# A change to a kernel

A Trainium2 kernel in Tile. Each change is traced through the code before it is run; then its result is given, and at the end why.

## The inputs

From the reference program:

~~~python
kernel_name = 'mk_sandwich_d1_jaxref_r4_da72ca'
_drawn_inputs = setup_inputs
def setup_inputs(seed: int=0):
    np.random.seed(seed)
    _w = jnp.asarray
    def _L0_attn_setup():
        import jax, jax.numpy as jnp
        import numpy as np
        DIM = 256
        DIM_HEAD = 64
        HEADS = DIM // DIM_HEAD
        B, N = (2, 512)
        LN_EPS = 1e-05
        RMS_EPS = 1e-08
        def _rmsnorm(x, gamma):
            d = x.shape[-1]
            norm = jnp.linalg.norm(x, axis=-1, keepdims=True) * d ** (-0.5)
            return x / jnp.maximum(norm, RMS_EPS) * gamma
        def _layernorm(x, gamma, beta):
            mu = jnp.mean(x, axis=-1, keepdims=True)
            var = jnp.var(x, axis=-1, keepdims=True)
            return (x - mu) * jax.lax.rsqrt(var + LN_EPS) * gamma + beta
        key = jax.random.key(seed)
        ks = jax.random.split(key, 8)
        s = DIM ** (-0.5)
        return {'x': jax.random.normal(ks[0], (B, N, DIM), dtype=jnp.float32), 'ln_gamma': jnp.ones((DIM,), jnp.float32), 'ln_beta': jnp.zeros((DIM,), jnp.float32), 'q_gamma': jnp.ones((DIM_HEAD,), jnp.float32), 'k_gamma': jnp.ones((DIM_HEAD,), jnp.float32), 'w_q': jax.random.normal(ks[1], (DIM, DIM), jnp.float32) * s, 'w_k': jax.random.normal(ks[2], (DIM, DIM), jnp.float32) * s, 'w_v': jax.random.normal(ks[3], (DIM, DIM), jnp.float32) * s, 'w_o': jax.random.normal(ks[4], (DIM, DIM), jnp.float32) * s, 'b_o': jnp.zeros((DIM,), jnp.float32)}
    _L0_attn_in = _L0_attn_setup()
    def _L0_ffn_setup():
        import jax, jax.numpy as jnp
        import numpy as np
        B, S, H, E = (2, 2048, 256, 8)
        SCALE = 0.5
        key = jax.random.key(seed)
        k1, k2 = jax.random.split(key)
        x = jax.random.normal(k1, (B, S, H), dtype=jnp.float32)
        gate_w = jax.random.normal(k2, (E, H), dtype=jnp.float32) * 0.02
        coeff = SCALE * (1.0 + 0.05 * jnp.arange(E, dtype=jnp.float32))
        expert_w = coeff[:, None, None] * jnp.eye(H, dtype=jnp.float32)
        return {'x': x, 'gate_w': gate_w, 'expert_w': expert_w}
    _L0_ffn_in = _L0_ffn_setup()
    _d = {'L0_attn_x': _L0_attn_in['x'], 'L0_attn_ln_gamma': _L0_attn_in['ln_gamma'], 'L0_attn_ln_beta': _L0_attn_in['ln_beta'], 'L0_attn_q_gamma': _L0_attn_in['q_gamma'], 'L0_attn_k_gamma': _L0_attn_in['k_gamma'], 'L0_attn_w_q': _L0_attn_in['w_q'], 'L0_attn_w_k': _L0_attn_in['w_k'], 'L0_attn_w_v': _L0_attn_in['w_v'], 'L0_attn_w_o': _L0_attn_in['w_o'], 'L0_attn_b_o': _L0_attn_in['b_o'], 'L0_ffn_gate_w': _L0_ffn_in['gate_w'], 'L0_ffn_expert_w': _L0_ffn_in['expert_w']}
    _x0 = _d['L0_attn_x']
    _d['L0_attn_x'] = jax.random.normal(jax.random.fold_in(jax.random.key(seed), 1), (2, 2048, 256), dtype=_x0.dtype)
    del _x0
    return _d
def setup_inputs(seed=0):
    import zlib
    import numpy as np
    out = dict(_drawn_inputs(seed))
    spreads = {'L0_attn_ln_gamma': (1.0, 0.2),
     'L0_attn_ln_beta': (0.0, 0.1),
     'L0_attn_q_gamma': (1.0, 0.2),
     'L0_attn_k_gamma': (1.0, 0.2),
     'L0_attn_b_o': (0.0, 0.1)}
    factors = {}
    for name, (base, spread) in spreads.items():
        noise = np.random.default_rng([zlib.crc32(name.encode()), seed]).standard_normal(out[name].shape)
        drawn = base * np.exp(spread * noise) if base else spread * noise
        out[name] = jnp.asarray(drawn.astype(out[name].dtype))
    for name, factor in factors.items():
        out[name] = (out[name] * factor).astype(out[name].dtype)
    return out
~~~

## The kernel

This version passes the check below. Parts that the changes do not touch are left out, as marked.

~~~python
# ... lines 1 to 4 stand in the diff
from concourse.masks import make_identity, make_upper_triangular
from concourse._compat import with_exitstack
F32 = mybir.dt.float32
I32 = mybir.dt.int32
U32 = mybir.dt.uint32
AF = mybir.ActivationFunctionType
ALU = mybir.AluOpType
AX = mybir.AxisListType
# ... lines 13 to 32 left out
):
    nc = tc.nc
    P = 128
    B, N, D = x.shape
    E = gate_w.shape[0]
    DH = q_gamma.shape[0]
    H = D // DH
    NCH = D // P
    NT = N // P
    NTT = B * NT
    KB = 512
    NKB = N // KB
    QT4 = KB // P
    XG = 4
    HP = P // DH
    const = ctx.enter_context(tc.tile_pool(name="const", bufs=1))
# ... lines 49 to 52 left out
    def load_x(g, pool, tag="xg", bufs=2):
# ... lines 54 to 77 left out
    early = ctx.enter_context(ExitStack())
    raw = early.enter_context(tc.tile_pool(name="raw_w", bufs=2))
# ... lines 80 to 97 left out
    bo = const.tile([P, D], F32, tag="bo", name="bo")
# ... lines 99 to 110 left out
    nc.scalar.activation(bound, gmx2, AF.Sqrt, scale=float(DH))
# ... lines 112 to 117 left out
    def turn_weight(w, pt, dst):
# ... lines 119 to 123 left out
        nc.vector.tensor_copy(dst, pt.rearrange("p (i o) c -> p i (o c)", i=NCH))
    psum_w = early.enter_context(
        tc.tile_pool(name="psum_w", bufs=2, space=bass.MemoryType.PSUM)
    )
    for i, (w, name) in enumerate(((wq_raw, "pt_wq"), (wk_raw, "pt_wk"))):
        pt = psum_w.tile([P, KB // P, P], F32, tag="ps_w", name=name)
        turn_weight(w, pt, wqkT[:, :, i, :])
    early.close()
# ... lines 132 to 137 left out
    def choose(small, pg, t, pick=None):
# ... lines 139 to 144 left out
        if pick is None:
# ... lines 146 to 148 left out
    def bounded_path():
        psum = path.enter_context(
            tc.tile_pool(name="psum_b", bufs=1, space=bass.MemoryType.PSUM)
# ... lines 152 to 155 left out
        small = path.enter_context(tc.tile_pool(name="small_b", bufs=8))
        kv = path.enter_context(tc.tile_pool(name="kv", bufs=2))
        path.enter_context(
            tc.manual_schedule(
                engines={
                    mybir.EngineType.PE,
                    mybir.EngineType.DVE,
# ... lines 163 to 167 left out
        wk = path.enter_context(tc.tile_pool(name="wk", bufs=2))
        route = path.enter_context(tc.tile_pool(name="route", bufs=1))
        dram = path.enter_context(
            tc.tile_pool(name="dram", bufs=1, space=bass.MemoryType.DRAM)
# ... lines 172 to 174 left out
        before = route.tile([P, P], F32, tag="before", name="before")
# ... lines 176 to 181 left out
        def turn_values():
            turn_weight(wv_raw, four(ps_m("pt_wv")), wvT)
            yield
        def turn_rest():
            nc.gpsimd.tensor_scalar(g_q8, g_q, DH**-0.5, None, ALU.mult)
            yield
            turn_weight(wo_raw, four(ps_m("pt_wo")), woT)
            turn_gate(four(ps_m("pt_gate")))
            yield
        def tables():
            make_upper_triangular(nc, before, 1.0, diag=False)
            nc.gpsimd.memset(allones, 1.0)
            for r, step, per_partition in ((col, 1, 0), (col128, P, 0), (token, P, 1)):
                nc.gpsimd.iota(
                    r,
                    [[step, r.shape[-1]]],
                    base=0,
                    channel_multiplier=per_partition,
                    allow_small_or_imprecise_dtypes=True,
                )
            yield
        def ps_m(name):
# ... lines 204 to 209 stand in the diff
            nc.vector.tensor_scalar(t[:, :n], src, scale, shift, ALU.mult, op)
            nc.gpsimd.tensor_tensor(dst, t[:, :n], mhalf[:, :n], ALU.pow)
        def moments(src, name):
            st = small.tile([P, nc.vector.BN_STATS_DIM], F32, tag="st", name=f"st_{name}")
# ... lines 214 to 218 left out
        def norm(src, name, shift=None):
            mv, rs = moments(src, name)
            if shift is None:
                shift = small.tile([P, 1], F32, tag="shift", name=f"shift_{name}")
            if attending:
# ... lines 224 to 231 stand in the diff
        def norm_on_act(dst, src, name):
            a = small.tile([P, 4], F32, tag="onact", name=f"onact_{name}")
            total, less, square, sd = (a[:, i : i + 1] for i in range(4))
            nc.scalar.activation(dst, src, AF.Copy, accum_out=total)
            nc.scalar.activation(less, total, AF.Copy, scale=-1.0 / D)
# ... lines 237 to 244 stand in the diff
        class Batch:
            def __init__(self, b):
                self.b = b
                self.QT = [None] * NKB
# ... lines 249 to 251 left out
        def project(bt, t):
            n = f"{bt.b}_{t}"
            src = x_tile(bt.b * NT + t)
            mv, rs = moments(src, f"a{n}")
            rsqrt(rs, mv[:, 1:2], 1.0 + LN_EPS, LN_EPS * LN_EPS, ALU.add)
            yield
            xn = wk.tile([P, D], F32, tag="xn", name=f"xn_{n}")
            nc.vector.tensor_scalar(xn, src, mv[:, 0:1], rs, ALU.subtract, ALU.mult)
            yield
            pt = ps_m(f"pt_x{n}")
# ... lines 262 to 265 left out
            xnT = wk.tile([P, NCH, P], F32, tag="xnT", name=f"xnT_{n}")
            for c in range(NCH):
                nc.scalar.activation(
                    xnT[:, c, :],
                    pt[:, c * P : (c + 1) * P],
                    AF.Identity,
                    bias=b_ln[:, c : c + 1],
                    scale=g_ln[:, c : c + 1],
                )
            yield
            pqk = ps_m(f"pqk{n}")
# ... lines 277 to 284 left out
            pv = ps_m(f"pv{n}")
# ... lines 286 to 293 left out
            qk = wk.tile([P, 2 * D], F32, tag="qk", name=f"qk_{n}", bufs=4)
            nc.scalar.copy(qk, pqk)
            nc.scalar.copy(bt.V[:, t, :], pv[:, :D])
            sq = wk.tile([P, 2 * D], F32, tag="sq", name=f"sq_{n}", bufs=1)
            nc.scalar.activation(sq, qk, AF.Square)
            yield
            ss = small.tile([P, 2 * H], F32, tag="ss", name=f"ss_{n}")
            nc.vector.tensor_reduce(
                ss, sq.rearrange("p (g d) -> p g d", d=DH), AX.X, ALU.add
# ... lines 303 to 305 left out
            yield
# ... lines 307 to 310 left out
            yield
            pt = ps_m(f"pt_qk{n}")
# ... lines 313 to 317 left out
            qb, j = divmod(t, QT4)
            if bt.QT[qb] is None:
                bt.QT[qb] = kv.tile([P, NCH, KB], F32, tag="QT", name=f"QT{n}", bufs=NKB + 1)
            pt3 = pt.rearrange("p (c n) -> p c n", n=P)
            qt = bt.QT[qb][:, :, bass.ts(j, P)]
            nc.scalar.activation(
                bt.KT[:, :, cols], pt3[:, NCH : 2 * NCH, :], AF.Copy, scale=g_k
# ... lines 325 to 327 left out
            else:
                nc.scalar.activation(qt, pt3[:, :NCH, :], AF.Copy, scale=g_q8)
            bt.done.add(t)
            yield
        def expert_weights(e):
            w = load_raw(raw, expert_w[e], f"we_raw{e}")
            yield
            yield
            wt = raw.tile([P, NCH, D], F32, tag="wraw", name=f"weT{e}")
            turn_weight(w, four(ps_m(f"pt_we{e}")), wt)
            for c in range(NCH):
                own = wt[:, c, c * P : (c + 1) * P]
                nc.vector.tensor_tensor(own, own, ident, ALU.add)
            nc.sync.dma_start(out=weTd[e], in_=wt)
            yield
        weD = None
        ring = []
        rows = []
        def more_room():
            for i in range(2):
                acc = wk.tile([P, HP, KB], F32, tag="acc", name=f"rows{i}", bufs=2)
                rows.extend(acc[:, r, i : i + D] for r in range(HP) for i in range(0, KB, D))
            KT = batches[-1].KT
            ring.extend(
# ... lines 352 to 355 left out
        def load_experts():
            nonlocal weD
            v = kv.tile([P, NT, D], F32, tag="V", name="ring")
            ring.extend(v[:, i : i + NCH, :] for i in range(0, NT, NCH))
            xg = wk.tile([P, 6, D], F32, tag="rows", name="rows", bufs=1)
            rows.extend(xg[:, i, :] for i in range(6))
            weD = kv.tile([P, NCH, E, D], F32, tag="KT", name="weD")
            for e in range(E):
                nc.sync.dma_start(out=weD[:, :, e, :], in_=weTd[e])
            yield
# ... lines 366 to 371 stand in the diff
                self.exp = route.tile([P, self.S], I32, tag=f"exp{name}", name=f"exp{name}")
                self.away = route.tile([P, n], F32, tag=f"away{name}", name=f"away{name}")
                rows = dict(x2=n * P, x2n=n * P, fn=self.S * P)
                for k, v in rows.items():
                    setattr(self, k, dram.tile([v, D], F32, tag=k + name, name=k + name))
        def order(gr):
            T, S, n = gr.T, gr.S, gr.name
            ps = ps_m(f"rank{n}")
# ... lines 380 to 382 left out
            rank = ps[:, : T * E].rearrange("p (t e) -> p t e", e=E)
            count = ps[:, P : P + T * E].rearrange("p (t e) -> p t e", e=E)
            def te(name):
                return wk.tile([P, NT, E], F32, tag="te", name=f"{name}{n}", bufs=3)[:, :T, :]
            upto = te("count")
            nc.vector.tensor_copy(upto, count)
            k = 1
            while k < T:
                more = te(f"upto{k}_")
                nc.vector.tensor_copy(more[:, :k, :], upto[:, :k, :])
                nc.vector.tensor_tensor(
                    more[:, k:, :], upto[:, k:, :], upto[:, : T - k, :], ALU.add
# ... lines 395 to 397 left out
            over = wk.tile([P, E, NT], F32, tag="over", name=f"over{n}", bufs=1)[:, :, :T]
# ... lines 399 to 404 left out
            tiles = small.tile([P, E], F32, tag="tiles", name=f"tiles{n}")
            nc.vector.tensor_reduce(tiles, over, AX.X, ALU.add)
            end = tiles
            k = 1
            while k < E:
                more = small.tile([P, E], F32, tag="tiles", name=f"end{k}_{n}")
                nc.vector.tensor_copy(more[:, :k], end[:, :k])
                nc.vector.tensor_tensor(more[:, k:], end[:, k:], end[:, : E - k], ALU.add)
                end = more
                k *= 2
            start = small.tile([P, E], F32, tag="start", name=f"start{n}")
            nc.vector.tensor_tensor(start, end, tiles, ALU.subtract)
            w = te("w")
            nc.vector.tensor_tensor(w, upto, count, ALU.subtract)
            nc.vector.tensor_tensor(w, w, rank, ALU.add)
            nc.vector.scalar_tensor_tensor(
                w, start.unsqueeze(1).to_broadcast([P, T, E]), float(P), w, ALU.mult, ALU.add
# ... lines 422 to 424 left out
            nc.vector.tensor_reduce(pos, w, AX.X, ALU.add)
            nc.vector.tensor_copy(gr.pos, pos)
            yield
            sl = wk.tile([P, NT + E, E - 1], F32, tag="over", name=f"sl{n}", bufs=1)[:, :S, :]
            nc.vector.tensor_tensor(
                sl,
                end[:, : E - 1].unsqueeze(1).to_broadcast([P, S, E - 1]),
                col[:, :S].unsqueeze(2).to_broadcast([P, S, E - 1]),
                ALU.is_le,
            )
            exp = small.tile([P, NT + E], F32, tag="exp", name=f"expf{n}", bufs=1)[:, :S]
            nc.vector.tensor_reduce(exp, sl, AX.X, ALU.add)
            nc.vector.tensor_copy(gr.exp, exp)
            ge = wk.tile([P, NT, NT + E], F32, tag="ge", name=f"ge{n}", bufs=1)[:, :T, : S + 1]
            nc.vector.tensor_tensor(
                ge,
                pos.unsqueeze(2).to_broadcast([P, T, S + 1]),
                col128[:, : S + 1].unsqueeze(1).to_broadcast([P, T, S + 1]),
# ... lines 443 to 445 left out
            nc.vector.tensor_reduce(tile_1, ge, AX.X, ALU.add)
            row = small.tile([P, NT], F32, tag="row", name=f"row{n}", bufs=1)[:, :T]
            nc.vector.tensor_scalar(row, tile_1, -float(P), float(P), ALU.mult, ALU.add)
            nc.vector.tensor_tensor(row, row, pos, ALU.add)
            ids = wk.tile([P, NT, NT + E], F32, tag="ids", name=f"ids{n}", bufs=1)[:, :T, :S]
            nc.vector.tensor_tensor(ids, ge[:, :, :S], ge[:, :, 1:], ALU.subtract)
            nc.vector.tensor_tensor(
                ids, ids, token[:, :T].unsqueeze(2).to_broadcast([P, T, S]), ALU.mult
            )
            inrow = []
            for t in range(0, T, QT4):
                eq = wk.tile([P, 2 * D], F32, tag="qk", name=f"inrow{n}_{t}", bufs=4)
                inrow.append(eq.rearrange("p (t d) -> p t d", d=P))
                nc.vector.tensor_tensor(
                    inrow[-1],
                    row[:, t : t + QT4].unsqueeze(2).to_broadcast([P, QT4, P]),
                    col.unsqueeze(1).to_broadcast([P, QT4, P]),
                    ALU.is_equal,
                )
            yield
            yield
            ps = ps_m(f"src{n}")
            for t in range(T):
                nc.tensor.matmul(
                    ps[:, :S],
                    inrow[t // QT4][:, t % QT4, :],
                    ids[:, t, :],
                    start=(t == 0),
                    stop=(t == T - 1),
                )
            nc.vector.tensor_copy(gr.src, ps[:, :S])
# ... lines 477 to 486 stand in the diff
            n = f"{gr.name}{j}"
            assert ring and rows, "a tile of places with no room"
            w, xg = ring.pop(0), rows.pop(0)
            nc.gpsimd.indirect_dma_start(
                out=xg,
                out_offset=None,
                in_=gr.x2n[:, :],
# ... lines 494 to 499 left out
                engines=[mybir.EngineType.SP],
                min_val=0,
                max_val=E - 1,
            )
# ... lines 504 to 541 stand in the diff
            if attending:
                z = wk.tile([P, 2 * D], F32, tag="fg", name=f"fg{n}")
            else:
                if not free:
                    qt = kv.tile([P, NCH, KB], F32, tag="QT", name=f"fg{n}", bufs=NKB + 1)
                    free.extend(qt[:, c, :] for c in range(NCH))
                z = free.pop(0)
            o, x2 = z[:, :D], z[:, D:]
            nc.gpsimd.indirect_dma_start(
                out=o,
                out_offset=None,
                in_=gr.fn[:, :],
                in_offset=bass.IndirectOffsetOnAxis(ap=gr.pos[:, t : t + 1], axis=0),
                bounds_check=gr.S * P - 1,
# ... lines 556 to 570 stand in the diff
                rows = slice(r * DH, (r + 1) * DH)
                nc.tensor.matmul(
                    pys[:, r, c * D : (c + 1) * D],
                    oT[rows, bass.ts(j, P)],
                    woT[rows, c, :],
# ... lines 576 to 584 stand in the diff
                    rt[:, r * QT4 + j : r * QT4 + j + 1],
                    y,
                    ALU.mult,
                    ALU.add,
                )
                y = z
# ... lines 591 to 636 stand in the diff
                    pg[:, :E],
                    xT[:, c, :],
                    gateT[:, c, :],
# ... lines 640 to 647 stand in the diff
                    queue.append((now, order(gr)))
                    queue.sort(key=lambda q: q[0])
                return
            f = None
            EB = KB // D
# ... lines 653 to 659 stand in the diff
                            nc.tensor.matmul(
                                pes[:, r].rearrange("p e d -> p (e d)"),
                                xT[:, c, :],
                                weD[:, c, e + r * EB : e + (r + 1) * EB, :].rearrange(
                                    "p e d -> p (e d)"
                                ),
# ... lines 666 to 671 stand in the diff
                pe = pes[:, e // EB % HP, e % EB, :]
                if f is None:
                    nc.vector.tensor_scalar(z, pe, pick[:, e : e + 1], None, ALU.mult)
                else:
                    nc.vector.scalar_tensor_tensor(
# ... lines 677 to 702 stand in the diff
            begun.update((g, now) for g in new)
# ... lines 704 to 711 stand in the diff
        steps = [
            (b, qb, c, kc)
            for b in range(B)
            for qb in range(NKB)
# ... lines 716 to 719 left out
        for name, first, n in (("A", 0, NT), ("B", NT, NT - QT4)):
            groups.append(Group(name, n))
            groups[-1].first = first
        queue.append((NT + NT * NKB + 4, load_experts()))
        queue.append((2, turn_values()))
        queue.append((3, turn_rest()))
        queue.append((NT + 4, tables()))
        PAIR = 2
        def fetch(g):
            load_x(g, None)
            yield
        def projected(t):
            return NT + 4 + 3 * t
        for t in range(NT):
            queue.append((projected(t), project(batches[1], t)))
        for g in range(2, NTT // XG):
            last = (g - 1) * XG - 1
            queue.append((last + 1 if last < NT else projected(last - NT) + 1, fetch(g)))
        for e in range(E):
            queue.append((NT + 2 * e, expert_weights(e)))
        queue.sort(key=lambda q: q[0])
        def ready(i):
            b, qb, c, kc = steps[i]
            return batches[b].done.issuperset({kc, *range(qb * QT4, (qb + 1) * QT4)})
        def scores(i):
            b, qb, c, kc = steps[i]
            bt = batches[b]
            s = ps_s(f"s{i}")
            for r in range(HP):
                rows = slice(r * DH, (r + 1) * DH)
                nc.tensor.matmul(
                    s[:, r, :],
                    bt.KT[rows, c, bass.ts(kc, P)],
                    bt.QT[qb][rows, c, :],
                    start=True,
                    stop=True,
                )
            p = wk.tile([P, HP, KB], F32, tag="p", name=f"p{i}", bufs=5)
            nc.scalar.activation(p, s, AF.Exp, bias=nbound)
            return p
        def block_sums(i, acc, rt):
            sm = ps_m(f"sm{i}")
            for r in range(HP):
                for j in range(QT4):
                    nc.tensor.matmul(
                        sm[:, r * QT4 + j : r * QT4 + j + 1],
                        acc[:, r, bass.ts(j, P)],
                        ones,
# ... lines 768 to 775 stand in the diff
            if kc == 0:
                first = p
            elif kc == 1:
                acc = wk.tile([P, HP, KB], F32, tag="acc", name=f"acc{i}", bufs=2)
                nc.vector.tensor_tensor(acc, first, p, ALU.add)
            else:
                nc.vector.tensor_tensor(acc, acc, p, ALU.add)
        def weigh(i, p):
            nonlocal po
            b, qb, c, kc = steps[i]
            if kc == 0:
                po = psum.tile([P, KB], F32, tag="ps_o", name=f"po{i}", bufs=1)
            for r in range(HP):
                h = c * HP + r
                nc.tensor.matmul(
                    po[r * DH : (r + 1) * DH, :],
                    batches[b].V[:, kc, h * DH : (h + 1) * DH],
                    p[:, r, :],
# ... lines 794 to 799 stand in the diff
        now = lead = 0
        while not all(ready(i) for i in range(PAIR)):
            between(now)
            now += 1
# ... lines 804 to 815 stand in the diff
            now += 1
            for i, p in zip(mine, held):
                weigh(i, p)
            held = ahead
            b, qb, c, kc = steps[mine[-1]]
            if kc == NT - 1:
# ... lines 822 to 850 stand in the diff
        )
        raw = path.enter_context(tc.tile_pool(name="raw_g", bufs=2))
        small = path.enter_context(tc.tile_pool(name="small_g", bufs=4))
        gst = path.enter_context(tc.tile_pool(name="gst", bufs=1))
# ... lines 855 to 858 left out
        def ps_s(name):
            return psum.tile([P, KB], F32, tag="ps_s", name=name, bufs=5)
        def ps_t(name):
            return psum.tile([P, KB // P, P], F32, tag="ps_t", name=name, bufs=2)
# ... lines 863 to 867 left out
        def norm_scalars(src, name):
# ... lines 869 to 873 left out
            nc.scalar.activation(sd, mv[:, 1:2], AF.Sqrt, bias=eps)
# ... lines 875 to 877 left out
        def layernorm(dst, src, name):
            mean, rs = norm_scalars(src, name)
            nc.vector.tensor_scalar(dst, src, mean, rs, ALU.subtract, ALU.mult)
        ys = [gst.tile([P, D], F32, tag=f"y{t}", name=f"y{t}") for t in range(NTT)]
        with ExitStack() as attn_ctx:
            kv = attn_ctx.enter_context(tc.tile_pool(name="kv", bufs=1))
            wk = attn_ctx.enter_context(tc.tile_pool(name="wk", bufs=2))
            def project(b):
                QT = kv.tile([P, NCH, N], F32, tag="QT", name=f"QT{b}")
# ... lines 887 to 889 left out
                def norms(t):
                    n = f"{b}_{t}"
                    x1 = wk.tile([P, D], F32, tag="x1", name=f"x1_{n}")
                    layernorm(x1, x_tile(b * NT + t), f"a{n}")
                    xn = wk.tile([P, D], F32, tag="xn", name=f"xn_{n}")
                    layernorm(xn, x1, f"b{n}")
                    xns[t] = xn
                def products(t):
                    n = f"{b}_{t}"
                    xn = xns.pop(t)
# ... lines 900 to 902 left out
                    xnT = wk.tile([P, NCH, P], F32, tag="xnT", name=f"xnT_{n}")
                    for c in range(NCH):
                        nc.scalar.activation(
                            xnT[:, c, :],
                            pt[:, c, :],
                            AF.Identity,
                            bias=b_ln[:, c : c + 1],
                            scale=g_ln[:, c : c + 1],
# ... lines 911 to 930 left out
                    sq = wk.tile([P, 2 * D], F32, tag="sq", name=f"sq_{n}", bufs=1)
                    nc.scalar.activation(sq, pqk, AF.Square)
                    ss = small.tile([P, 2 * H], F32, tag="ss", name=f"ss_{n}")
                    nc.vector.tensor_reduce(
                        ss, sq.rearrange("p (g d) -> p g d", d=DH), AX.X, ALU.add
# ... lines 936 to 980 left out
            def attend(b, QT, KT, V):
                osbs = {}
                def scores(qt, h):
                    n = f"{b}_{qt}_{h}"
                    hp, r0 = divmod(h * DH, P)
                    rows = slice(r0, r0 + DH)
                    banks = []
                    mx4 = small.tile([P, NKB], F32, tag="mx4", name=f"mx4_{n}")
                    for c in range(NKB):
                        s = ps_s(f"s{n}_{c}")
                        nc.tensor.matmul(
                            s,
                            QT[rows, hp, bass.ts(qt, P)],
                            KT[rows, hp, bass.ts(c, KB)],
                            start=True,
                            stop=True,
                        )
                        nc.vector.tensor_reduce(mx4[:, c : c + 1], s, AX.X, ALU.max)
                        banks.append(s)
                    nmx = small.tile([P, 1], F32, tag="nmx", name=f"nmx_{n}")
                    nc.vector.tensor_reduce(nmx, mx4, AX.X, ALU.max, negate=True)
                    p = wk.tile([P, N], F32, tag="p", name=f"p_{n}")
                    sum4 = small.tile([P, NKB], F32, tag="sum4", name=f"sum4_{n}")
                    for c in range(NKB):
                        nc.scalar.activation(
                            p[:, bass.ts(c, KB)],
                            banks[c],
                            AF.Exp,
                            bias=nmx,
                            accum_out=sum4[:, c : c + 1],
                        )
                    return p, sum4
                def values(qt, h, p, sum4):
# ... lines 1014 to 1040 left out
                    rt = small.tile([P, 1], F32, tag="rt", name=f"rt_{n}")
# ... lines 1042 to 1047 left out
                def project_out(qt):
                    n = f"{b}_{qt}"
                    osb = osbs.pop(qt)
                    pt = ps_t(f"pt_o{n}")
                    for c in range(NCH):
                        nc.tensor.transpose(pt[:, c, :], osb[:, c * P : (c + 1) * P], ident)
                    oT = wk.tile([P, NCH, P], F32, tag="oT", name=f"oT_{n}")
                    nc.scalar.copy(oT, pt[:, :NCH, :])
                    py = ps_s(f"py{n}")
                    for c in range(NCH):
                        nc.tensor.matmul(
                            py[:, :D],
                            oT[:, c, :],
                            woT[:, c, :],
                            start=(c == 0),
                            stop=(c == NCH - 1),
                        )
                    nc.vector.tensor_tensor(ys[b * NT + qt], py[:, :D], bo, ALU.add)
                units = [(qt, h) for qt in range(NT) for h in range(H)]
                held = scores(*units[0])
                for i, (qt, h) in enumerate(units):
                    ahead = scores(*units[i + 1]) if i + 1 < len(units) else None
# ... lines 1070 to 1076 left out
        ffn = path.enter_context(tc.tile_pool(name="ffn", bufs=3))
        x2s, x2ns, banks, picks, fs = {}, {}, {}, {}, {}
        def residual(t):
            zn = ffn.tile([P, D], F32, tag="zn", name=f"zn{t}")
            layernorm(zn, ys[t], f"z{t}")
            x2 = ffn.tile([P, D], F32, tag="x2", name=f"x2_{t}", bufs=5)
            nc.gpsimd.tensor_tensor(x2, x_tile(t), zn, ALU.add)
            x2n = ffn.tile([P, D], F32, tag="x2n", name=f"x2n{t}")
            layernorm(x2n, x2, f"y{t}")
            x2s[t], x2ns[t] = x2, x2n
        def experts(t):
# ... lines 1088 to 1090 left out
            xT = ffn.tile([P, NCH, P], F32, tag="xT", name=f"xT{t}")
# ... lines 1092 to 1128 left out
        def finish(t):
            fn = ffn.tile([P, D], F32, tag="fn", name=f"fn{t}")
            layernorm(fn, fs.pop(t), f"f{t}")
            o = ffn.tile([P, D], F32, tag="o", name=f"o{t}")
            nc.gpsimd.tensor_tensor(o, x2s.pop(t), fn, ALU.add)
            nc.sync.dma_start(out=out_f[t * P : (t + 1) * P, :], in_=o)
# ... lines 1135 to 1163 left out
def kernel(**inputs):
# ... lines 1165 to 1170 left out
    arrays, args = {}, []
    for name in _INS:
        a = _np.ascontiguousarray(inputs[name])
        arrays[f"in_{name}_dram"] = a
        args.append(nc.dram_tensor(f"in_{name}_dram", a.shape, _mybir.dt.from_np(a.dtype), kind="ExternalInput").ap())
    for i, (shape, dtype) in enumerate(_OUTS):
        dt = _mybir.dt.from_np(_np.dtype(dtype))
        args.append(nc.dram_tensor(f"out_{i}_dram", shape, dt, kind="ExternalOutput").ap())
# ... lines 1179 to 1183 left out
~~~

## The check

Each version is built for the chip and then run in the instruction-level simulator with its race detector on. The run must end, and the outputs must be finite and agree with the reference within bounds. A version can fail by a data race, a semaphore race, a deadlock, NaN or inf, wrong values, a read of memory that it has not written, or a refusal by the build. The simulator fills memory that was never written with NaN and refuses most reads of bytes that still belong to an earlier tile. Tile gives a tile its slot at its first write; tiles of one tag take their slots in the order in which the code first writes them, while other ready work may be reordered; a deadlock over slots is found when the kernel is built.

## Change 1, to the kernel above

~~~diff
--- before.py
+++ after.py
@@ -1,4 +1,5 @@
 from contextlib import ExitStack
+from typing import NamedTuple
 import concourse.bass as bass
 import concourse.tile as tile
 from concourse import mybir
@@ -204,6 +205,16 @@
             return psum.tile([P, KB], F32, tag="ps_m", name=name, bufs=3)
         def ps_s(name):
             return psum.tile([P, HP, KB], F32, tag="ps_s", name=name, bufs=2)
+        class Next(NamedTuple):
+            engine: str
+            cost: float
+            wait: float = 0.2
+            take: str = ""
+            give: str = ""
+            later: bool = False
+        then = Next
+        def later(*args, **kw):
+            return Next(*args, later=True, **kw)
         def rsqrt(dst, src, scale, shift, op):
             n = src.shape[-1]
             t = small.tile([P, 2 * H], F32, tag="rs_t", name="rs_t")
@@ -224,8 +235,10 @@
                 rsqrt(rs, mv[:, 1:2], 1.0, LN_EPS, ALU.add)
                 nc.gpsimd.tensor_scalar(shift, mv[:, 0:1], rs, -1.0, ALU.mult, ALU.mult)
             else:
+                yield then("ACT", 0.2)
                 sd = small.tile([P, 1], F32, tag="sd", name=f"sd_{name}")
                 nc.scalar.activation(sd, mv[:, 1:2], AF.Sqrt, bias=eps)
+                yield then("DVE", 0.4)
                 nc.vector.reciprocal(rs, sd)
                 nc.vector.tensor_scalar(shift, mv[:, 0:1], rs, -1.0, ALU.mult, ALU.mult)
             return rs, shift
@@ -237,8 +250,10 @@
             sq = wk.tile([P, 2 * D], F32, tag="sq", name=f"sq_{name}", bufs=1)
             nc.scalar.activation(sq[:, :D], dst, AF.Square, bias=less, accum_out=square)
             nc.scalar.activation(sd, square, AF.Sqrt, bias=eps, scale=1.0 / D)
+            yield then("DVE", 0.2, give="m")
             rs = small.tile([P, 1], F32, tag="rs", name=f"rs_{name}")
             nc.vector.reciprocal(rs, sd)
+            yield then("ACT", 0.2)
             shift = small.tile([P, 1], F32, tag="shift", name=f"shift_{name}")
             nc.scalar.activation(shift, less, AF.Copy, scale=rs)
             return rs, shift
@@ -366,6 +381,7 @@
         class Group:
             def __init__(self, name, n):
                 self.name, self.T, self.S, self.met = name, n, n + E - 1, 0
+                self.left = self.S
                 self.picks = route.tile([P, n, E], F32, tag=f"picks{name}", name=f"picks{name}")
                 self.pos = route.tile([P, n], U32, tag=f"pos{name}", name=f"pos{name}")
                 self.src = route.tile([P, self.S], U32, tag=f"src{name}", name=f"src{name}")
@@ -477,10 +493,12 @@
             at = now + 1
             for j in range(S):
                 at += 0.34 if at >= len(steps) // PAIR + lead else 1
-                queue.append((at, early(places(gr, j))))
+                g = opens(early(places(gr, j)), Next("POOL", 1.3), 1, lambda: ring and rows)
+                queue.append((at, g))
             for t in range(T):
                 at += 0.5 if at >= len(steps) // PAIR + lead else 1
-                queue.append((at + 4, early(collect(gr, t))))
+                g = opens(early(collect(gr, t)), Next("POOL", 1.3), 3, lambda: not gr.left)
+                queue.append((at + 4, g))
             queue.sort(key=lambda q: q[0])
             yield
         def places(gr, j):
@@ -504,38 +522,43 @@
             nc.sync.dma_start(
                 out=w, in_=weTd[bass.ds(e, 1)].rearrange("e p c d -> p (e c) d")
             )
-            yield
+            yield later("PE", 0.3, 3.0, take="mx")
             if attending:
-                yield
+                yield later("PE", 0.3, take="mx", give="mx")
             pt = ps_m(f"pt_g{n}")
             for c in range(NCH):
                 nc.tensor.transpose(
                     pt[:, c * P : (c + 1) * P], xg[:, c * P : (c + 1) * P], ident
                 )
+            yield then("ACT", 0.4)
             xT = wk.tile([P, NCH, P], F32, tag="xT", name=f"xT{n}", bufs=4)
             nc.scalar.copy(xT, pt[:, :D].rearrange("p (c n) -> p c n", n=P))
-            yield
-            pe = ps_m(f"pe{n}")
+            rows.append(xg)
+            yield later("PE", 0.9, take="mf", give="m")
+            pe = ps_m(f"pe{n}")[:, :D]
             for c in range(NCH):
                 nc.tensor.matmul(
-                    pe[:, :D], xT[:, c, :], w[:, c, :], start=(c == 0), stop=(c == NCH - 1)
+                    pe, xT[:, c, :], w[:, c, :], start=(c == 0), stop=(c == NCH - 1)
                 )
             ring.append(w)
-            rows.append(xg)
             f = wk.tile([P, D], F32, tag="fl", name=f"f{n}", bufs=5)
-            pe = pe[:, :D]
+            yield then("ACT", 1.5 if j % 3 == 0 else 0.4, give="x")
             if attending:
                 nc.vector.tensor_copy(f, pe)
-                scale, shift = norm(f, f"f{n}")
+                yield then("DVE", 0.7, give="m")
+                scale, shift = yield from norm(f, f"f{n}")
             elif j % 3:
                 nc.scalar.copy(f, pe)
-                scale, shift = norm(f, f"f{n}")
+                yield then("DVE", 0.7, give="m")
+                scale, shift = yield from norm(f, f"f{n}")
             else:
-                scale, shift = norm_on_act(f, pe, f"f{n}")
-            yield
+                scale, shift = yield from norm_on_act(f, pe, f"f{n}")
+            yield later("ACT", 0.6)
             nc.scalar.activation(f, f, AF.Identity, bias=shift, scale=scale)
             nc.sync.dma_start(out=gr.fn[j * P : (j + 1) * P, :], in_=f)
-            yield
+            gr.left -= 1
+            yield later("", 0.0, 2.5)
+            yield later("", 0.0, give="f")
         free = []
         def collect(gr, t):
             n = f"{gr.name}{t}"
@@ -556,15 +579,16 @@
                 oob_is_err=False,
             )
             nc.sync.dma_start(out=x2, in_=gr.x2[t * P : (t + 1) * P, :])
-            yield
-            yield
+            yield later("DVE", 0.5, 3.0)
+            if attending:
+                yield later("DVE", 0.5)
             nc.vector.scalar_tensor_tensor(
                 o, x2, gr.away[:, t : t + 1], o, ALU.add, ALU.add
             )
             tt = gr.first + t
             nc.sync.dma_start(out=out_f[tt * P : (tt + 1) * P, :], in_=o)
-            yield
-        def project_out(tt, j, parts, y, tag, bufs):
+            yield later("", 0.0)
+        def project_out(tt, j, parts, y, dst=None):
             pys = ps_s(f"py{tt}")
             ends = [(c, r, *p) for c, p in parts for r in range(HP)]
             for c, r, oT, rt in ends:
@@ -576,9 +600,11 @@
                     start=True,
                     stop=True,
                 )
+            yield then("DVE", 0.5 * len(ends) + 0.7)
             for c, r, oT, rt in ends:
-                how = (tag, bufs) if (c, r) == ends[-1][:2] else ("y", 3)
-                z = wk.tile([P, D], F32, tag=how[0], name=f"y{tt}_{c}_{r}", bufs=how[1])
+                z = dst
+                if dst is None or (c, r) != ends[-1][:2]:
+                    z = wk.tile([P, D], F32, tag="y", name=f"y{tt}_{c}_{r}", bufs=3)
                 nc.vector.scalar_tensor_tensor(
                     z,
                     pys[:, r, c * D : (c + 1) * D],
@@ -591,46 +617,50 @@
             return y
         firsts_of = {}
         def first_chunk(tt, j, oT, rt):
-            firsts_of[tt] = project_out(tt, j, [(0, (oT, rt))], bo, "y0", QT4)
-            yield
+            y = wk.tile([P, D], F32, tag="y0", name=f"y0_{tt}", bufs=QT4)
+            firsts_of[tt] = yield from project_out(tt, j, [(0, (oT, rt))], bo, y)
+            yield later("", 0.0, give="s")
         def tokens(bt, qb, j, oTs, rts, gr):
             tt = bt.b * NT + qb * QT4 + j
             parts = list(enumerate(zip(oTs, rts)))[1 if tt in firsts_of else 0 :]
-            y = project_out(tt, j, parts, firsts_of.get(tt, bo), "y", 3)
-            xr = wk.tile([P, D], F32, tag="xr", name=f"xr{tt}")
+            if gr:
+                y, xr = None, wk.tile([P, D], F32, tag="xr", name=f"xr{tt}")
+            else:
+                kept = wk.tile([P, HP, KB], F32, tag="p", name=f"kept{tt}", bufs=5)
+                x2n, last = kept[:, 0, :D], kept[:, 0, D:]
+                y, xr = kept[:, 1, D:], last
+            y = yield from project_out(tt, j, parts, firsts_of.get(tt, bo), y)
             nc.sync.dma_start(out=xr, in_=x_f[tt * P : (tt + 1) * P, :])
             if gr:
                 away = gr.away[:, tt - gr.first : tt - gr.first + 1]
             else:
                 away = small.tile([P, 1], F32, tag="away", name=f"away{tt}")
-            scale, _ = norm(y, f"z{tt}", away)
-            yield
+            scale, _ = yield from norm(y, f"z{tt}", away)
+            yield later("DVE", 1.2, give="s")
             x2 = wk.tile([P, D], F32, tag="x2", name=f"x2_{tt}", bufs=4)
             nc.vector.scalar_tensor_tensor(x2, y, scale, xr, ALU.mult, ALU.add)
-            scale, shift = norm(x2, f"y{tt}")
-            yield
+            scale, shift = yield from norm(x2, f"y{tt}")
+            yield later("ACT", 0.6)
             if gr:
                 x2n = wk.tile([P, D], F32, tag="x2n", name=f"x2n{tt}")
-            else:
-                kept = wk.tile([P, HP, KB], F32, tag="p", name=f"kept{tt}", bufs=5)
-                x2n, last = kept[:, 0, :D], kept[:, 0, D:]
             nc.scalar.activation(x2n, x2, AF.Identity, bias=shift, scale=scale)
             if gr:
                 rows = slice((tt - gr.first) * P, (tt - gr.first + 1) * P)
                 nc.sync.dma_start(out=gr.x2[rows, :], in_=x2)
                 nc.sync.dma_start(out=gr.x2n[rows, :], in_=x2n)
-            yield
+            yield later("PE", 0.3, take="m")
             pt = ps_m(f"pt_f{tt}")
             for c in range(NCH):
                 nc.tensor.transpose(
                     pt[:, c * P : (c + 1) * P], x2n[:, c * P : (c + 1) * P], ident
                 )
+            yield then("ACT", 0.4)
             if gr:
                 xT = wk.tile([P, NCH, P], F32, tag="xT", name=f"xT{tt}", bufs=4)
             else:
                 xT = kept[:, 1, :D].rearrange("p (c n) -> p c n", n=P)
             nc.scalar.copy(xT, pt[:, :D].rearrange("p (c n) -> p c n", n=P))
-            yield
+            yield later("PE", 0.4, take="m", give="m")
             pg = ps_m(f"pg{tt}")
             for c in range(NCH):
                 nc.tensor.matmul(
@@ -640,8 +670,9 @@
                     start=(c == 0),
                     stop=(c == NCH - 1),
                 )
+            yield then("DVE", 0.8)
             pick = choose(small, pg[:, :E], tt, gr and gr.picks[:, tt - gr.first, :])
-            yield
+            yield later("PE", 3.8, take="" if gr else "s", give="m")
             if gr:
                 gr.met += 1
                 if gr.met == gr.T:
@@ -653,7 +684,7 @@
             for e in range(E):
                 if e % (HP * EB) == 0:
                     if e:
-                        yield
+                        yield then("PE", 3.8, -1.8, take="s", give="s")
                     pes = ps_s(f"pe{tt}_{e}").rearrange("p r (e d) -> p r e d", d=D)
                     for r in range(HP):
                         for c in range(NCH):
@@ -666,6 +697,7 @@
                                 start=(c == 0),
                                 stop=(c == NCH - 1),
                             )
+                    yield then("DVE", 2.0 if e == 0 else 2.7)
                 z = last
                 if (e + 1) % (HP * EB):
                     z = wk.tile([P, D], F32, tag="f", name=f"f{tt}_{e}")
@@ -677,26 +709,42 @@
                         z, pe, pick[:, e : e + 1], f, ALU.mult, ALU.add
                     )
                 f = z
-            scale, shift = norm(f, f"f{tt}")
-            both = small.tile([P, 1], F32, tag="both", name=f"both{tt}")
-            nc.gpsimd.tensor_tensor(both, shift, away, ALU.add)
-            yield
-            nc.scalar.activation(f, f, AF.Identity, bias=both, scale=scale)
-            yield
-            nc.vector.tensor_tensor(f, f, x2, ALU.add)
+            scale, shift = yield from norm(f, f"f{tt}")
+            yield later("ACT", 0.6, give="s")
+            nc.scalar.activation(f, f, AF.Identity, bias=shift, scale=scale)
+            yield later("DVE", 0.5)
+            nc.vector.scalar_tensor_tensor(f, f, away, x2, ALU.add, ALU.add)
             nc.sync.dma_start(out=out_f[tt * P : (tt + 1) * P, :], in_=f)
-            yield
+            yield later("", 0.0)
         queue, running = [], []
         def early(g):
             firsts.add(g)
             return g
         firsts, begun = set(), {}
+        have = dict(m=3, s=2, x=4, f=4)
+        def settle(g, step):
+            if step is None or step is running:
+                nexts.pop(g, None)
+                return
+            nexts[g] = step
+            for k in step.give:
+                have[k] += 1
+        nexts = {}
+        def advance(g):
+            while True:
+                step = nexts.get(g) or opening.pop(g, None)
+                for k in step.take if step else ():
+                    have[k] -= 1
+                step = next(g, running)
+                settle(g, step)
+                if step is None or step is running or step.later:
+                    return step is not running
         def between(now):
             new = []
             while queue and queue[0][0] <= now:
                 new.append(queue.pop(0)[1])
                 if new[-1] in firsts:
-                    next(new[-1])
+                    advance(new[-1])
             old = running[:]
             running.extend(new)
             due = old + [g for g in new if g not in firsts]
@@ -704,8 +752,44 @@
             if now < NT + 4:
                 due.sort(key=lambda g: now - begun[g] != 2)
             for g in due:
-                if next(g, running) is running:
+                if not advance(g):
                     running.remove(g)
+        def finish():
+            ready, clear = {}, {}
+            while queue or running:
+                best = None
+                for rank, g in enumerate(running + [g for _, g in queue]):
+                    step = nexts.get(g) or opening.get(g) or Next("", 0.0)
+                    if any(have[k] < step.take.count(k) for k in step.take):
+                        continue
+                    if g in gates and not gates[g]():
+                        continue
+                    at = max(ready.get(g, 0.0), clear.get(step.engine, 0.0))
+                    key = (at, order_of.get(g, 0), rank)
+                    if best is None or key < best[0]:
+                        best = key, g, step
+                (at, *_), g, step = best
+                if g not in running:
+                    queue[:] = [q for q in queue if q[1] is not g]
+                    running.append(g)
+                gates.pop(g, None)
+                opening.pop(g, None)
+                end = at + step.cost
+                clear[step.engine] = end if step.engine else 0.0
+                for k in step.take:
+                    have[k] -= 1
+                step = next(g, running)
+                settle(g, step)
+                if step is running:
+                    running.remove(g)
+                else:
+                    ready[g] = end + (step.wait if step else 0.0)
+        opening, gates, order_of = {}, {}, {}
+        def opens(g, step, order, gate=None):
+            opening[g], order_of[g] = step, order
+            if gate:
+                gates[g] = gate
+            return g
         batches = [Batch(b) for b in range(B)]
         for t in range(NT):
             queue.append((t, project(batches[0], t)))
@@ -768,8 +852,10 @@
                         start=True,
                         stop=True,
                     )
+            yield then("DVE", 0.3)
             nc.vector.reciprocal(rt, sm[:, : HP * QT4])
-            yield
+            summed[0] = i
+            yield later("", 0.0)
         def add(i, p):
             nonlocal acc, first
             kc = steps[i][3]
@@ -794,6 +880,7 @@
                     start=(kc == 0),
                     stop=(kc == NT - 1),
                 )
+        summed = [None]
         po = acc = first = None
         oTs, rts = [], []
         attending = True
@@ -804,12 +891,12 @@
         held = [scores(i) for i in range(PAIR)]
         for g in range(len(steps) // PAIR):
             mine = range(g * PAIR, (g + 1) * PAIR)
-            then = [i + PAIR for i in mine if i + PAIR < len(steps)]
-            while not all(ready(i) for i in then):
+            following = [i + PAIR for i in mine if i + PAIR < len(steps)]
+            while not all(ready(i) for i in following):
                 between(now)
                 now += 1
             lead = now - g
-            ahead = [scores(i) for i in then]
+            ahead = [scores(i) for i in following]
             for i, p in zip(mine, held):
                 add(i, p)
             between(now)
@@ -822,29 +909,28 @@
                 oT = wk.tile([P, KB], F32, tag="oT", name=f"oT{g}", bufs=4)
                 nc.scalar.copy(oT, po)
                 rt = small.tile([P, HP * QT4], F32, tag="rt", name=f"rt{g}")
-                queue.append((now, block_sums(g, acc, rt)))
+                queue.append((now, opens(block_sums(g, acc, rt), Next("PE", 1.0), 0)))
                 oTs.append(oT)
                 rts.append(rt)
                 if b == B - 1 and qb == NKB - 1 and c < NCH - 1:
                     for j in range(QT4):
                         tt = b * NT + qb * QT4 + j
-                        queue.append((now + 2 + j, first_chunk(tt, j, oT, rt)))
+                        w = opens(first_chunk(tt, j, oT, rt), Next("PE", 0.5, take="s"), 0)
+                        queue.append((now + 2 + j, w))
                 if c == NCH - 1:
                     tt = b * NT + qb * QT4
                     gr = next((g for g in groups if g.first <= tt < g.first + g.T), None)
                     last = gr and tt + QT4 == gr.first + gr.T
-                    gap = 1 if last else 4 if then else 1
+                    gap = 1 if last else 4 if following else 1
                     for j in range(QT4):
-                        queue.append(
-                            (now + 1 + gap * j, tokens(batches[b], qb, j, oTs, rts, gr))
-                        )
+                        w = tokens(batches[b], qb, j, oTs, rts, gr)
+                        opens(w, Next("PE", 0.5, take="s"), 0, lambda: summed[0] == len(steps) // PAIR - 1)
+                        queue.append((now + 1 + gap * j, w))
                     oTs, rts = [], []
                 queue.sort(key=lambda q: q[0])
         attending = False
         more_room()
-        while queue or running:
-            between(now)
-            now += 1
+        finish()
     def general_path():
         psum = path.enter_context(
             tc.tile_pool(name="psum_g", bufs=1, space=bass.MemoryType.PSUM)
~~~

### Trace

1. Hunks in diff order:
   - Import of `NamedTuple`.
   - `Next`, `then` and `later` are added.
   - `norm` and `norm_on_act` become generators (small tags `sd`, `rs`, `shift`).
   - `Group.left` is added.
   - `order` wraps `places` and `collect` in `opens` with gates.
   - `places` gets typed yields, and `rows.append(xg)` moves up (tags `ps_m`, `xT`, `fl`).
   - `collect` loses one wait outside attention.
   - `project_out` is a generator with `dst`.
   - `tokens` puts y and xr into `kept` (tag `p`), and the tail add uses `away` directly.
   - `have`, `settle`, `advance` and `finish` are added.
   - `block_sums` sets `summed`.
   - The local list `then` is renamed `following`.
   - The last loop becomes `finish()`.

2. Does any caller still use `norm` as a plain call? The printed callers in `places` and `tokens` all say `yield from`. `project` calls `moments`, which has no yield in the printed part. `first_chunk` and `tokens` take the result of `project_out` through `yield from`. In the attending branch `norm` yields nothing, so it runs inline as before. The main loop no longer assigns `then`, so the alias stays `Next`.

3. `advance` in attention: a plain `yield` gives None, `settle` pops, and the result is True. A `then` continues the loop and a `later` stops it. For `places` the stops are gather; blank; transposes and xT; product and norm; activation and store; then two blank ones. Compute lands in the same slots as before. The last place popped at X stores `fn` at X+4, and the first collect is popped at X+5, so its gather is still issued after every `fn` store.

4. Resource counts, `places` in attention (m=3, x=4, f=4):
   - First advance takes m and x, and the next yield gives both back.
   - They are taken again for `pt`. `give="m"` comes after the xT copy.
   - m and f are taken for `pe`. `give="x"` follows the matmuls, `give="m"` follows the copy, and f comes back at the end.
   - Group tokens take s and give it at `later("DVE", 1.2, give="s")`. m is taken twice and given twice.
   - `first_chunk` takes s and gives s. All balance.

5. What is in flight when `finish` starts? Call N0 the time at the end of block b=1, qb=2. Group B tokens start at N0+1 to N0+4. The last reaches `gr.met += 1` on its sixth advance, at N0+9. By the printed yields `order` runs at N0+10 to N0+13. The last attending `between` is at N0+15. So `order`, whose `ps_m` takes no credit, is over, and exactly one place (B0) has been started. Group A's last collect starts about 57 trips into batch 1, which has 64. Counts at entry are m=3, s=2, x=4, f=4.

6. B0 crosses the switch: its pending step is `later("PE", 0.3, 3.0, take="mx")`. `finish` takes m and x and resumes it, `attending` is False, and it goes straight to `pt`. Its gate `ring and rows` holds after `more_room()`.

7. Can `sm` overfill `ps_m` (3 slots), since `block_sums` takes no credit? At time 0 it has order 0, ahead of places (1) and collects (3), so it goes first. PE clears at 1.0 and its reciprocal is due at 1.2. Only B0's transposes (PE at 1.0) can come between. Two tiles are live, under three.

8. That ordering also serves `more_room`, which takes the two `acc` slots. The last `acc` is read by `block_sums` matmuls, emitted before any new gather. `tokens` reads `rt`, but its gate asks `summed[0] == len(steps) // PAIR - 1`, i.e. 127, set after `nc.vector.reciprocal(rt, ...)` with i=g=127. No read of unwritten `rt`.

9. Tags in `finish`, with 4 ungrouped tokens and at most 4 places past `pe`:
   - `fl`: 4 of 5. `xT`: 4 of 4, tokens using `kept`.
   - `x2`: 4 of 4. `away`: 4 of 8.
   - `shift`: one per token at most (the z norm writes `away`) plus 4 places, 8 of 8. `rs` and `mv` are also 8 of 8.
   - `y` and `f` tiles live only inside one segment. `y0`: 4 of 4.
   - `sq` with one buffer is written and finished within one segment of `norm_on_act`.

10. `ps_s` (2 slots): `yield then("PE", 3.8, -1.8, take="s", give="s")` gives only after the products of e=0..3 have been read in code, then takes again. The negative wait alters an estimate, and through it perhaps the order in which `finish` emits the units, but no data dependency of these products. After e=7, s comes back following `norm`.

11. Overlaps inside `kept` ([128, 2, 512]): x2n is [0, :256], `last` and xr are [0, 256:], xT is [1, :256], y is [1, 256:]. xr is read in x2 before e=3 writes `last`. e=4 reads `last` into an `f` tile, and e=7 writes it again from such a tile. y is read last in x2. No live bytes are overwritten.

12. `rows.append(xg)` now follows the xT copy. The only readers of xg, the transposes, are already emitted, so a later gather is ordered behind them by tile tracking. w is still returned after its matmuls.

13. Arithmetic: before, bias = shift + away and then + x2. Now f·scale + shift, then (f + away) + x2 on VectorE with a [P,1] scalar. Same sum. `away` is written by the z norm long before. All three tensors are in SBUF, which is legal.

14. Can `finish` find no candidate, leaving `best` None? Holders of f need nothing more. Holders of x wait for m and f, and m holders drain without waiting. Tokens hold neither m nor s while waiting for another. Ring and row entries return. Collects wait for `not gr.left`; left starts at S and drops once per place. Progress always exists.

15. Collects: 12 tiles use 6 `QT` tiles over 5 slots. Collects 10 and 11 start at least 13 after the first, which is due on VectorE at 4.3. Only a VectorE kept full by order 0 work for several units would reorder that. Tokens start near 1.5 while 19 gathers alone need about 25, so most token work should precede. This is not proved exactly.

16. Weighing: no certain fault was found. The riskiest new thing is slot order in `finish`, above all `ps_m` and `ps_s`, closed by `if any(have[k] < step.take.count(k) for k in step.take)` with gives placed after the last reader. The residue is a slot deadlock from an estimate-driven order. The forecast is a pass.

Verdict before the run: it passes the check (chance of passing: 85 in 100).

### Result

The version passed the check.

## Why change 1 passed

A near version deadlocked:

~~~text
DeadlockException: Deadlock detected!
Tile xr30_6757 (needed by I-6758, InstDMACopy from kernel.py::626) is waiting for a slot of tag 'xr' of pool 'wk' (bufs=2); all of that tag's slots are held by xr28_6664, xr29_6700.
Tile y30_1_1_6755 (needed by I-6756, InstTensorScalarPtr from kernel.py::607) is waiting for a slot of tag 'y' of pool 'wk' (bufs=3); all of that tag's slots are held by y28_1_1_6662, y29_1_1_6698, y30_1_0_6753.
If the tiles on a line above must be live at the same time, raise bufs= for their tag or give some of them another tag.
  line 1261, in kernel: with _tile.TileContext(nc) as tc:
~~~

From that version to this one:

~~~diff
--- before.py
+++ after.py
@@ -589,5 +589,5 @@
             nc.sync.dma_start(out=out_f[tt * P : (tt + 1) * P, :], in_=o)
             yield later("", 0.0)
-        def project_out(tt, j, parts, y, tag, bufs):
+        def project_out(tt, j, parts, y, dst=None):
             pys = ps_s(f"py{tt}")
             ends = [(c, r, *p) for c, p in parts for r in range(HP)]
@@ -603,6 +603,7 @@
             yield then("DVE", 0.5 * len(ends) + 0.7)
             for c, r, oT, rt in ends:
-                how = (tag, bufs) if (c, r) == ends[-1][:2] else ("y", 3)
-                z = wk.tile([P, D], F32, tag=how[0], name=f"y{tt}_{c}_{r}", bufs=how[1])
+                z = dst
+                if dst is None or (c, r) != ends[-1][:2]:
+                    z = wk.tile([P, D], F32, tag="y", name=f"y{tt}_{c}_{r}", bufs=3)
                 nc.vector.scalar_tensor_tensor(
                     z,
@@ -617,11 +618,17 @@
         firsts_of = {}
         def first_chunk(tt, j, oT, rt):
-            firsts_of[tt] = yield from project_out(tt, j, [(0, (oT, rt))], bo, "y0", QT4)
+            y = wk.tile([P, D], F32, tag="y0", name=f"y0_{tt}", bufs=QT4)
+            firsts_of[tt] = yield from project_out(tt, j, [(0, (oT, rt))], bo, y)
             yield later("", 0.0, give="s")
         def tokens(bt, qb, j, oTs, rts, gr):
             tt = bt.b * NT + qb * QT4 + j
             parts = list(enumerate(zip(oTs, rts)))[1 if tt in firsts_of else 0 :]
-            y = yield from project_out(tt, j, parts, firsts_of.get(tt, bo), "y", 3)
-            xr = wk.tile([P, D], F32, tag="xr", name=f"xr{tt}")
+            if gr:
+                y, xr = None, wk.tile([P, D], F32, tag="xr", name=f"xr{tt}")
+            else:
+                kept = wk.tile([P, HP, KB], F32, tag="p", name=f"kept{tt}", bufs=5)
+                x2n, last = kept[:, 0, :D], kept[:, 0, D:]
+                y, xr = kept[:, 1, D:], last
+            y = yield from project_out(tt, j, parts, firsts_of.get(tt, bo), y)
             nc.sync.dma_start(out=xr, in_=x_f[tt * P : (tt + 1) * P, :])
             if gr:
@@ -637,7 +644,4 @@
             if gr:
                 x2n = wk.tile([P, D], F32, tag="x2n", name=f"x2n{tt}")
-            else:
-                kept = wk.tile([P, HP, KB], F32, tag="p", name=f"kept{tt}", bufs=5)
-                x2n, last = kept[:, 0, :D], kept[:, 0, D:]
             nc.scalar.activation(x2n, x2, AF.Identity, bias=shift, scale=scale)
             if gr:
~~~

The place most exposed is slot use by tokens 28 to 31 in `finish()`. A token returns its `s` credit at `yield later("DVE", 1.2, give="s")`, before the x2 instruction reads `y` and `xr`. So `s=2` does not limit how many tokens hold those two tiles.

The near version kept final `y` in tag `y` (3 slots) and `xr` in a tag of 2. Its message shows tokens 28 and 29 holding both `xr` slots, and `y28_1_1`, `y29_1_1`, `y30_1_0` holding all `y` slots, while token 30 asks for more. The reads that would free tokens 28 and 29 are emitted later. Likely `manual_schedule`, which lists DVE, keeps them behind token 30's blocked write.

This version gives each ungrouped token its own `kept` tile, with `y, xr = kept[:, 1, D:], last`. Four such tiles fit the 5 slots of tag `p`. In `finish()` tag `y` then serves only intermediates, read by the next loop trip with no yield between; grouped tokens still keep their final `y` there. Only grouped tokens use `xr`, and they have finished before `finish()`.

In the earlier kernel, `due = old + ...` advanced an old token to its x2 before the next token, one trip later, wrote its `y`. The deciding rule, a slot held until its last reader, comes from the code and the message.

On a chip. No chip run of this version is shown, and a pass in the simulator leaves that open.

The trace in hindsight. The outcome was right, but the deciding point was only half reached. Step 9 clears tag `y` and step 11 clears the overlaps inside `kept`. No step counts `xr`, or the four `kept` tiles against tag `p`'s 5.

Step 4 is false: "First advance takes m and x". The first takes nothing (`Next("POOL", 1.3)`); the second takes them.

Step 15 is false: "19 gathers alone need about 25". B0 has already gathered, so 18 remain, 23.4 units.

Step 14's progress holds for credits only; the near version had the same credits and deadlocked on slots. Step 16's credit line likewise does not guard `y` or `xr`.

The pass settles step 15's doubt over `QT` slots for this build. Steps 2 and 5 rest partly on left-out lines.

To carry over. When fixed trips are replaced by a credit-driven order, list for each tag the tiles still unread when a credit is given back, and count them against `bufs` for as many units as may then start.
